# A change to a kernel

A Trainium2 kernel in raw Bass. Each change is traced through the code before it is run; then its result is given, and at the end why.

## The inputs

From the reference program:

~~~python
kernel_name = 'mk_perceiver_d4_seqx_r4_76f787'
~~~

The reference program's inputs, by name, type and shape:

~~~text
x: float32 [1, 128, 256]
ctx_1024: float32 [1, 12544, 256]
mask_BxS2_bf1: bool [1, 12544]
L0_xattn_Wq: float32 [256, 256]
L0_xattn_bq: float32 [256]
L0_xattn_Wk: float32 [256, 256]
L0_xattn_bk: float32 [256]
L0_xattn_Wv: float32 [256, 256]
L0_xattn_bv: float32 [256]
L0_xattn_Wo: float32 [256, 256]
L0_xattn_bo: float32 [256]
L0_attn_W_q: float32 [256, 256]
L0_attn_W_dkv: float32 [256, 64]
L0_attn_W_uk: float32 [64, 256]
L0_attn_W_uv: float32 [64, 256]
L0_attn_W_o: float32 [256, 256]
L0_attn_ln_gamma: float32 [64]
L0_attn_ln_beta: float32 [64]
L0_ffn_w_gate: float32 [768, 256]
L0_ffn_w_up: float32 [768, 256]
L0_ffn_w_down: float32 [256, 768]
L1_xattn_Wq: float32 [256, 256]
L1_xattn_bq: float32 [256]
L1_xattn_Wk: float32 [256, 256]
L1_xattn_bk: float32 [256]
L1_xattn_Wv: float32 [256, 256]
L1_xattn_bv: float32 [256]
L1_xattn_Wo: float32 [256, 256]
L1_xattn_bo: float32 [256]
L1_attn_w_qkv: float32 [256, 3072]
L1_attn_w_out: float32 [1024, 256]
L1_attn_b_out: float32 [256]
L1_attn_ln_gamma: float32 [256]
L1_attn_ln_beta: float32 [256]
L1_ffn_W1: float32 [8, 256, 1024]
L1_ffn_b1: float32 [8, 1024]
L1_ffn_W2: float32 [8, 1024, 256]
L1_ffn_b2: float32 [8, 256]
L1_ffn_Wr: float32 [256, 8]
L1_ffn_br: float32 [8]
L2_xattn_projection: float32 [64, 256]
L2_attn_Wqkv: float32 [16, 256, 48]
L2_attn_bqkv: float32 [16, 48]
L2_attn_Wout: float32 [256, 256]
L2_attn_bout: float32 [256]
L2_ffn_weight: float32 [256, 256]
L2_ffn_bias: float32 [256]
L3_xattn_Wq: float32 [256, 256]
L3_xattn_bq: float32 [256]
L3_xattn_Wk: float32 [256, 256]
L3_xattn_bk: float32 [256]
L3_xattn_Wv: float32 [256, 256]
L3_xattn_bv: float32 [256]
L3_xattn_Wo: float32 [256, 256]
L3_xattn_bo: float32 [256]
L3_xattn_theta: float32 [16]
L3_xattn_gate: float32 [256]
L3_attn_Wq: float32 [256, 256]
L3_attn_bq: float32 [256]
L3_attn_Wk: float32 [256, 256]
L3_attn_bk: float32 [256]
L3_attn_Wv: float32 [256, 256]
L3_attn_bv: float32 [256]
L3_attn_Wo: float32 [256, 256]
L3_attn_bo: float32 [256]
L3_ffn_Wg: float32 [4, 256]
L3_ffn_bg: float32 [4]
L3_ffn_Wi: float32 [1024, 256]
L3_ffn_Wo: float32 [256, 1024]
L3_ffn_A: float32 [4, 4, 256]
L3_ffn_B: float32 [4, 1024, 4]
~~~

## The kernel

This version passes the check below. Parts that the changes do not touch are left out, as marked.

~~~python
from contextlib import ExitStack
import numpy as np
import concourse.bass as bass
from concourse import mybir
ALU = mybir.AluOpType
ACT = mybir.ActivationFunctionType
F32 = mybir.dt.float32
F32R = mybir.dt.float32r
BF16 = mybir.dt.bfloat16
U8 = mybir.dt.uint8
U32 = mybir.dt.uint32
AX_X = mybir.AxisListType.X
P = 128
S = 128
# ... lines 15 to 21 left out
BANK = 512
# ... lines 23 to 63 left out
def constants():
    p = np.arange(P)
    half = DH // 2
    inv_freq = (np.float32(1.0) / np.float32(10000.0) ** (np.arange(half, dtype=np.float32) / np.float32(half)))
    angle = np.arange(S, dtype=np.float32)[None, :] * inv_freq.astype(np.float32)[(p % DH) % half][:, None]
    sign = np.where(p % DH < half, -1.0, 1.0)[:, None]
    high = 390656.0 * 256
    fill = np.where(p == 0, high, np.where(p == 1, 1e8 - high, 0.0))[:, None] * np.ones((1, P))
    made = {
        "identity": np.eye(P), "ones": np.ones((P, P)), "fill": fill,
        "causal": np.where(p[None, :] > p[:, None], NEG, 0.0), "causal_T": np.where(p[:, None] > p[None, :], NEG, 0.0),
        "rope_cos": np.cos(angle), "rope_sin": np.sin(angle) * sign,
        "head16": p[:, None] // 16 == np.arange(8)[None, :], "head32": p[:, None] // 32 == np.arange(4)[None, :],
        "neg_half": np.full((P, 1), -0.5),
        "turned": (p % DH < 2)[:, None],
        "turn_sign": np.where(p % DH == 0, -1.0, np.where(p % DH == 1, 1.0, 0.0))[:, None],
    }
    return np.concatenate([np.asarray(made[n], np.float32) for n, _ in CONSTS], axis=1)
class Order:
    def __init__(self, eng, sem):
        self.eng, self.sem, self.n = eng, sem, 0
    def after(self, ins):
        self.n += 1
        ins.then_inc(self.sem, 1)
        self.eng.wait_ge(self.sem, self.n)
class Layer:
    def __init__(self, net, name):
        self.net, self.nc, self.name = net, net.nc, name
        self.sems = {}
        self.ctx = ExitStack()
    def __getitem__(self, name):
        if name not in self.sems:
            self.sems[name] = self.nc.alloc_semaphore(f"{self.name}_{name}")
        return self.sems[name]
    def sb(self, name, shape, dt=F32):
# ... lines 99 to 104 stand in the diff
    def __exit__(self, *exc):
        self.ctx.close()
        if exc[0] is None:
            self.nc.clear_and_free_semaphores(list(self.sems.values()))
            self.nc.all_engine_barrier()
class Net:
    def __init__(self, nc, ctx, ins):
        self.nc, self.ins = nc, ins
        self.const_at, n = columns(CONSTS)
        self.const_sb = ctx.enter_context(nc.sbuf_tensor("consts", [P, n], F32))
        self.ident_bf = ctx.enter_context(nc.sbuf_tensor("ident_bf", [P, P], BF16))
        self.causal_bf = ctx.enter_context(nc.sbuf_tensor("causal_bf", [P, 4, P], BF16))
        self.causal_T_bf = ctx.enter_context(nc.sbuf_tensor("causal_T_bf", [P, 4, P], BF16))
        self.zeros_bf = ctx.enter_context(nc.sbuf_tensor("zeros_bf", [P, BANK], BF16))
        self.spread = ctx.enter_context(nc.sbuf_tensor("spread", [2 * H, H, 32], F32R))
        self.x = ctx.enter_context(nc.sbuf_tensor("x_rows", [S, D], F32))
        self.kv = ctx.enter_context(nc.sbuf_tensor("feature_sums", [64, D + 1], F32))
        self.turn = ctx.enter_context(nc.sbuf_tensor("turn", [P, 24], F32))
        self.arena = ctx.enter_context(nc.sbuf_tensor("weights", [P, ARENA], F32))
        self.loaded = [nc.alloc_semaphore(f"{n}_weights_loaded") for n in LAYERS]
        self.first_loaded = nc.alloc_semaphore("x_and_consts_loaded")
        self.second_part_loaded = nc.alloc_semaphore("L0_xattn_second_part_loaded")
    def const(self, name):
        a, b = self.const_at[name]
        return self.const_sb[:, a:b]
    def w(self, layer, name, **split):
        at = weights_at(layer)
        a, b = columns(PACKS[layer])[0][name]
        v = self.arena[:, at + a:at + b]
        return v.rearrange("p (c n) -> p c n", **split) if split else v
    def load_weights(self, eng, k):
        if k < len(LAYERS) and LAYERS[k] not in IN_PARTS:
            n, at = columns(PACKS[LAYERS[k]])[1], weights_at(LAYERS[k])
            eng.dma_start(self.arena[:, at:at + n], self.ins[f"pack_{LAYERS[k]}"]).then_inc(self.loaded[k], 16)
# ... lines 139 to 150 left out
    def __init__(self, L, bank=7):
        self.L, self.net, self.bank = L, L.net, bank
# ... lines 153 to 161 left out
        L, x = self.L, self.net.x
# ... lines 163 to 166 left out
        L = self.L
# ... lines 168 to 171 left out
        L = self.L
# ... lines 173 to 178 left out
        L = self.L
# ... lines 180 to 185 left out
        L = self.L
# ... lines 187 to 191 left out
        self.L, self.tag, self.src, self.C, self.dst, self.bank = L, tag, src, C, dst, bank
    def tensor(self, pe, ready, n=1):
        L, C = self.L, self.C
# ... lines 195 to 200 left out
        L, C = self.L, self.C
# ... lines 202 to 214 left out
def project_T(pe, out, xT, W, cols):
    C = W.shape[1]
    for c in range(C):
        last = pe.matmul(out, W[:, c, cols], xT[:, c, :], start=c == 0, stop=c == C - 1, skip_group_check=True)
# ... lines 219 to 223 left out
class SelfAttention:
# ... lines 225 to 227 left out
        self.L, self.dh, self.scale, self.causal, self.units = L, dh, scale, causal, units
# ... lines 229 to 238 left out
    def spread_vector(self, dve, u, qT):
        L, per = self.L, P // self.dh
        if u >= 2:
            dve.wait_ge(L["scores_ready"], u - 1)
        mask = L.net.const("head16" if self.dh == 16 else "head32")
        for b in range(self.blocks):
            last = dve.tensor_tensor(self.q_heads[:, u % 2, b * per:(b + 1) * per, :],
                                     times(qT[:, u * self.blocks + b, :], per), wide(mask, S), ALU.mult)
        last.then_inc(L["q_heads_ready"], 1)
    def scores(self, pe, u):
        L, per, bank = self.L, P // self.dh, u % 2 * 2
        pe.wait_ge(L["q_heads_ready"], u + 1)
        if u >= 2:
            pe.wait_ge(L[self.BANK_FREED], u - 1)
        for g in range(2):
            if self.causal:
                pe.matmul(L.ps[:, bank + g, :], L.net.ident_bf[:, :],
                          L.net.causal_bf[:, :, :].rearrange("p a b -> p (a b)"), start=True, stop=False,
                          skip_group_check=True)
            for h in range(4 * g, 4 * g + 4):
                last = pe.matmul(L.ps[:, bank + g, h % 4 * S:(h % 4 + 1) * S], self.q_heads[:, u % 2, h, :],
                                 self.kT[:, u * self.blocks + h // per, :], start=h % 4 == 0 and not self.causal,
                                 stop=h % 4 == 3, skip_group_check=True)
        last.then_inc(L["scores_ready"], 1)
    def output(self, pe, u):
        L, dh = self.L, self.dh
        pe.wait_ge(L["pT_ready_act"], u + 1)
        pe.wait_ge(L["pT_ready_dve"], u + 1)
        for h in range(self.HEADS):
            at = (u * self.HEADS + h) * dh
            last = pe.matmul(L.ps[:, u % 2 * 2, h * dh:(h + 1) * dh], self.pT[:, u % 2, h, :], self.v[:, at:at + dh],
                             start=h == 0, stop=h == self.HEADS - 1, skip_group_check=True)
        last.then_inc(L["out_in_psum"], 1)
    def tensor(self, pe, meanwhile=None):
# ... lines 273 to 278 stand in the diff
                pe.wait_ge(L["pT_ready_act"], u - 1)
                pe.wait_ge(L["pT_ready_dve"], u - 1)
            for h in range(self.HEADS):
# ... lines 282 to 294 stand in the diff
            if u < self.units:
                act.wait_ge(L["centred"], u + 1)
                p = self.p[:, u % 2, :, :]
                act.activation(p, p, ACT.Exp, scale=self.scale).then_inc(L["p_ready"], 1)
            if u:
                v, b = u - 1, 4 + (u - 1) % 2 * 2
                act.wait_ge(L["pT_in_psum"], v + 1)
                if v >= 2:
                    act.wait_ge(L["out_in_psum"], v - 1)
                act.activation(self.pT[:, v % 2, 0:4, :], L.ps[:, b, :].rearrange("p (h n) -> p h n", h=4),
                               ACT.Copy).then_inc(L["pT_ready_act"], 1)
    def divide(self, dve, u):
        L, dh, width = self.L, self.dh, self.HEADS * self.dh
        dve.wait_ge(L["out_in_psum"], u + 1)
        dve.tensor_tensor(self.out[:, u * width:(u + 1) * width].rearrange("p (h n) -> p h n", n=dh),
                          L.ps[:, u % 2 * 2, 0:width].rearrange("p (h n) -> p h n", n=dh),
                          wide(self.den[:, u % 2, 1, :], dh), ALU.mult).then_inc(L["attended"], 1)
    def vector(self, dve, qT):
        L, o = self.L, self.L.order(dve, "attention_dve")
        for u in range(self.units + 1):
            if u < self.units:
                dve.wait_ge(L["scores_ready"], u + 1)
                o.after(dve.tensor_reduce(self.mx[:, u % 2, :], self.scores_psum(u), AX_X, ALU.max))
                if u >= 2:
                    dve.wait_ge(L["pT_in_psum"], u - 1)
                dve.tensor_tensor(self.p[:, u % 2, :, :], self.scores_psum(u), wide(self.mx[:, u % 2, :], S),
                                  ALU.subtract).then_inc(L["centred"], 1)
                if u + 2 < self.units:
                    self.spread_vector(dve, u + 2, qT)
            if u:
                v, b = u - 1, 5 + (u - 1) % 2 * 2
                den = self.den[:, v % 2, :, :]
                dve.wait_ge(L["p_ready"], v + 1)
                o.after(dve.tensor_reduce(den[:, 0, :], self.p[:, v % 2, :, :], AX_X, ALU.add))
# ... lines 329 to 335 left out
class TransposedSelfAttention(SelfAttention):
    BANK_FREED = "centred"
    def output(self, pe, u):
        L, dh = self.L, self.dh
        pe.wait_ge(L["pT_ready"], u + 1)
        for h in range(self.HEADS):
            at, q = (u * self.HEADS + h) * dh, h % 4 * dh
            last = pe.matmul(L.ps[q:q + dh, 4, h // 4 * S:(h // 4 + 1) * S], self.v[:, at:at + dh],
                             self.pT[:, u % 2, h, :], start=True, stop=True, skip_group_check=True)
        last.then_inc(L["out_in_psum"], 1)
    def tensor(self, pe, features):
        L = self.L
# ... lines 348 to 367 left out
        L = self.L
# ... lines 369 to 387 left out
        L, o = self.L, self.L.order(dve, "attention_dve")
# ... lines 389 to 422 left out
    at, bank, before, used = {}, [], [], {}
# ... lines 424 to 441 left out
class CrossAttention:
    PIECES = 9
    PIECE_OPS = 7
    def __init__(self, L, causal=False, masked=False, turned=False, dequantizing=False):
        self.L, self.net, self.nc, self.dequantizing = L, L.net, L.nc, dequantizing
# ... lines 447 to 493 left out
        L = self.L
# ... lines 495 to 498 left out
    def pack_keys(self, sp, m, quarter):
        L, s = self.L, m % 3
# ... lines 501 to 506 left out
        sp.dma_start(self.k_packed[s][0:32, quarter, :, :].rearrange("p d t -> p (d t)").bitcast(F32),
                     self.k_ring[own, m % K_RING, 0, :, :].rearrange("p d t -> p (d t)").bitcast(F32))\
          .then_inc(L[f"packed{s}_{quarter}"], 16)
        sp.dma_start(self.k_packed[s][32:96, quarter, :, :].rearrange("p d t -> p (d t)").bitcast(F32),
                     self.k_ring[own, m % K_RING, :, :, :].rearrange("p a d t -> p a (d t)").bitcast(F32))\
          .then_inc(L[f"packed{s}_{quarter}"], 16)
    def load_key_mask(self, act, m):
        L, s = self.L, m % 3
# ... lines 515 to 518 left out
        L, s = self.L, n % 2
# ... lines 520 to 525 left out
        L = self.L
# ... lines 527 to 530 left out
        L, tail = self.L, slice(96, P)
# ... lines 532 to 540 left out
        L = self.L
# ... lines 542 to 553 left out
        L = self.L
# ... lines 555 to 561 left out
        L = self.L
# ... lines 563 to 573 left out
        L, ins = self.L, self.net.ins
# ... lines 575 to 610 left out
        L, xnT = self.L, self.norm.xnT
# ... lines 612 to 619 left out
    def pe_project(self, pe, n, part):
        if n >= NCHUNK:
            return
        L, x, (wk, wv) = self.L, self.ctx_halves[n % 3], self.w_halves
# ... lines 624 to 637 left out
        for a, b, e in terms:
            start, stop = (a, b, e) == terms[0], (a, b, e) == terms[-1]
            if part < 2:
                d = part
                last = pe.matmul(L.ps[:, KV_BANK, d * KEYS:(d + 1) * KEYS], wk[:, b, e, d * P:(d + 1) * P],
                                 x[:, a, e, :], start=start, stop=stop, skip_group_check=True)
            else:
                t = part - 2
                last = pe.matmul(L.ps[:, self.v_bank(n), t * D:(t + 1) * D], x[:, a, e, t * P:(t + 1) * P], wv[:, b, e, :],
                                 start=start, stop=stop, skip_group_check=True)
        if part % 2:
            last.then_inc(L["k_in_psum" if part == 1 else "v_in_psum"], 1)
    def pe_batch(self, pe, step, d):
# ... lines 651 to 653 left out
        L, batch, slot, bank = self.L, 2 * n + d, n % K_RING, self.L.ps[:, M_BANK:M_BANK + 4, :]
# ... lines 655 to 660 left out
        for strips in ((0, 1), (2, 3)) if step < LAG else ((0, 1, 2, 3),):
            if batch:
                pe.wait_ge(L["batch_reduced"], 2 * (batch - 1) + strips[-1] // 2 + 1)
            if self.masked:
                for r in strips:
                    own = slice(32 * r, 32 * r + 2)
                    pe.matmul(bank[:, r, :], self.fill_terms[own, :], times(self.fill_rows[n % 2][own, :], 2), start=True,
                              stop=False, tile_position=(32 * r, 0), skip_group_check=True)
            for k in range(2):
                for r in strips:
                    own = slice(32 * r, 32 * r + 32)
                    last = pe.matmul(bank[:, r, k * KEYS:(k + 1) * KEYS], self.q_hi[own, 8 * d + 2 * r + k, :],
                                     self.k_ring[own, slot, 0, d, :], start=not self.masked, stop=not cornered,
                                     tile_position=(32 * r, 0), skip_group_check=True)
                    if k and r % 2 and not cornered:
                        last.then_inc(L["batch_scored"], 1)
        if cornered:
            for r in range(4):
                for k in range(2):
                    last = pe.matmul(bank[:, r, (k + 1) * KEYS - P:(k + 1) * KEYS], self.net.ident_bf[:, :],
                                     self.net.causal_bf[:, 0, :], start=False, stop=True, skip_group_check=True)
# ... lines 682 to 684 left out
        L, bank = self.L, E_BANK[unit]
# ... lines 686 to 689 left out
        elif bank in E_BANKS:
# ... lines 691 to 693 left out
    def pe_unit(self, pe, m, u):
        if not 0 <= m < NCHUNK:
            return
        L, s, half, quarter = self.L, m % 3, u // 4, u % 4
        unit = E_AT["scores", m, u]
        bank = E_BANK[unit]
# ... lines 700 to 704 left out
        if half == 0:
            pe.wait_ge(L[f"packed{s}_{quarter}"], 32 * (m // 3 + 1))
# ... lines 707 to 710 left out
        if cornered:
            pe.matmul(L.ps[:, bank, :], self.net.ident_bf[:, :],
                      self.net.causal_T_bf[:, :, :].rearrange("p a b -> p (a b)"), start=True, stop=False,
                      skip_group_check=True)
        for d in range(DC):
            pair = quarter + 4 * d
            last = pe.matmul(L.ps[:, bank, d * 2 * S:(d + 1) * 2 * S],
                             self.k_packed[s][:, quarter, d, half * P:(half + 1) * P],
                             q[:, 2 * pair:2 * pair + 2, :].rearrange("p h n -> p (h n)"), start=not cornered,
                             stop=True, skip_group_check=True)
        last.then_inc(L["e_filled"], 1)
    def pe_turned(self, pe, b):
        L, unit = self.L, E_AT["turned", b]
# ... lines 724 to 727 left out
    def pe_factor(self, pe, b):
        L, unit = self.L, E_AT["factor", b]
        pe.wait_ge(L["e_drained"], E_AT["turned", b] + 1)
        self.pe_bank_free(pe, unit)
        for i in range(4):
            last = pe.matmul(L.ps[:, E_BANK[unit], i * S:(i + 1) * S],
                             self.net.spread[:, 4 * i:4 * i + 4, :].rearrange("p h n -> p (h n)"),
                             self.stage_T[0:2 * H, :], start=True, stop=True, skip_group_check=True)
        last.then_inc(L["e_filled"], 1)
    def pe_attend(self, pe, m, half):
        if not 0 <= m < NCHUNK:
            return
        L, t = self.L, 2 * m + half
# ... lines 741 to 743 left out
        for h in range(H):
            q, col = h % 4 * 32, h // 4 * S
            at = h % 8 // 2 * 4 + h // 8 * 2 + h % 2
            last = pe.matmul(L.ps[q:q + DH + 1, ACC_BANK, col:col + S], self.v_ring[:, m % V_RING, half, h, :],
                             self.p[t % P_RING][:, at, :], start=False, stop=True, skip_group_check=True)
        last.then_inc(L["tile_attended"], 1)
    def tensor(self, pe):
        L = self.L
# ... lines 752 to 755 left out
        pe.matmul(L.ps[:, ACC_BANK, :], self.net.zeros_bf[:, 0:P], self.net.zeros_bf[:, :], start=True, stop=True,
                  skip_group_check=True)
# ... lines 758 to 834 left out
        L, t, quarter = self.L, 2 * m + u // 4, u % 4
# ... lines 836 to 845 left out
        L = self.L
# ... lines 847 to 856 left out
        L = self.L
# ... lines 858 to 864 left out
        L, unit = self.L, E_AT["turned", b]
# ... lines 866 to 870 left out
        L, unit = self.L, E_AT["factor", b]
# ... lines 872 to 879 left out
        L, net = self.L, self.net
# ... lines 881 to 888 left out
        L = self.L
# ... lines 890 to 897 left out
        L, c = self.L, n % 3
# ... lines 899 to 904 left out
        L = self.L
# ... lines 906 to 911 left out
        L = self.L
# ... lines 913 to 915 left out
        L = self.L
# ... lines 917 to 958 left out
    def gpsimd(self, pool):
        L, ones = self.L, self.net.const("ones")
# ... lines 961 to 975 left out
        def split_keys(n):
# ... lines 977 to 982 left out
            if old >= 0:
                for quarter in range(4):
                    pool.wait_ge(L[f"packed{old % 3}_{quarter}"], 32 * (old // 3 + 1))
# ... lines 986 to 1008 left out
        L = self.L
# ... lines 1010 to 1028 left out
        L, tn = self.L, self.net.turn
# ... lines 1030 to 1041 left out
        L, batch = self.L, 2 * n + d
# ... lines 1043 to 1048 left out
        L, stage, first = self.L, self.stage, b % 2
# ... lines 1050 to 1068 left out
        L, acc = self.L, self.L.ps[:, ACC_BANK, :]
# ... lines 1070 to 1075 left out
        L = self.L
# ... lines 1077 to 1089 left out
        L, net = self.L, self.net
# ... lines 1091 to 1159 left out
        self.L, self.net = L, L.net
    def tensor(self, pe, n, banks):
        name, row_blocks = self.SHAPES[n]
        w = self.net.w(QUANTIZED, name, c=row_blocks)
        for k in range(12):
            r, c = k % row_blocks, k // row_blocks
            last = pe.transpose(self.L.ps[:, banks[k // 4], k % 4 * P:(k % 4 + 1) * P], w[:, r, c * P:(c + 1) * P],
                                self.net.const("identity"))
        last.then_inc(self.L["w_in_psum"], 1)
    def scalar(self, act, n, banks):
        w = self.net.w(QUANTIZED, self.SHAPES[n][0])
        act.wait_ge(self.L["w_in_psum"], n + 1)
        for k in range(3):
            last = act.activation(w[:, k * BANK:(k + 1) * BANK], self.L.ps[:, banks[k], :], ACT.Copy)
        last.then_inc(self.L["w_turned"], 1)
class LatentAttention:
    RANK = 64
    TURNED_IN = ((4, 5, 6), (0, 3, 7), (1, 3, 4))
    def __init__(self, L):
        self.L, self.net, self.norm = L, L.net, NormRows(L)
        sb = L.sb
        self.turned = TurnedWeights(L)
        self.qT, self.kT = sb("qT", [P, DC, S]), sb("kT", [P, DC, S])
        self.turned_part = sb("turned_part", [P, DC, S])
        self.lat = sb("lat", [S, self.RANK])
        self.latT = sb("latT", [self.RANK, S])
        self.lat_stats = sb("lat_stats", [S, 12])
        self.v, self.o = sb("v", [S, D]), sb("o", [S, D])
        self.oT = sb("oT", [P, DC, S])
        self.att = SelfAttention(L, DH, DH ** -0.5, True, 2, self.kT, self.v, self.o)
        self.attended = Transposed(L, "oT", self.o, DC, self.oT, 5)
    def w(self, name, **split):
        return self.net.w(self.L.name, name, **split)
    def sync(self, sp):
        self.net.load_weights(sp, LAYERS.index(self.L.name) + 1)
    def tensor(self, pe):
# ... lines 1196 to 1201 stand in the diff
        for bank, name in ((1, "W_q"), (2, "W_q_swapped")):
            for c in range(DC):
                last = project_T(pe, L.ps[:, bank, c * S:(c + 1) * S], xnT, self.w(name, c=DC),
                                 slice(c * P, (c + 1) * P))
            last.then_inc(L["q_in_psum"], 1)
        pe.wait_ge(L["lat_ready"], 1)
        pe.transpose(L.ps[0:n, 3, 0:S], self.lat[:, :], self.net.const("identity")).then_inc(L["latT_in_psum"], 1)
        pe.wait_ge(L["latT_ready"], 1)
        pe.wait_ge(L["w_turned"], 1)
        for bank, name in ((4, "W_uk"), (5, "W_uk_swapped")):
            for c in range(DC):
                last = pe.matmul(L.ps[:, bank, c * S:(c + 1) * S], self.w(name)[0:n, c * P:(c + 1) * P],
                                 self.latT[:, :], start=c == 0, stop=c == 1, skip_group_check=True)
            last.then_inc(L["k_in_psum"], 1)
        pe.matmul(L.ps[:, 6, 0:D], self.latT[:, :], self.w("W_uv")[0:n, :], start=True, stop=True)\
          .then_inc(L["v_in_psum"], 1)
        self.turned.tensor(pe, 1, self.TURNED_IN[1])
        pe.wait_ge(L["qk_ready"], 2)
        pe.wait_ge(L["v_ready"], 1)
# ... lines 1221 to 1228 stand in the diff
        self.turned.scalar(act, 0, self.TURNED_IN[0])
        act.wait_ge(L["latT_in_psum"], 1)
        act.activation(self.latT[:, :], L.ps[0:self.RANK, 3, 0:S], ACT.Copy).then_inc(L["latT_ready"], 1)
        act.wait_ge(L["v_in_psum"], 1)
        act.activation(self.v[:, :], L.ps[:, 6, 0:D], ACT.Copy).then_inc(L["v_ready"], 1)
        self.turned.scalar(act, 1, self.TURNED_IN[1])
        self.att.scalar(act)
        self.turned.scalar(act, 2, self.TURNED_IN[2])
        self.attended.scalar(act)
    def gpsimd(self, pool):
        L, st = self.L, self.lat_stats
        self.norm.gpsimd(pool)
        pool.wait_ge(L["lat_var_ready"], 1)
        pool.tensor_scalar(st[:, 8:9], st[:, 7:8], 1e-5, None, ALU.add).then_inc(L["lat_rstd_ready"], 1)
        pool.wait_ge(L["lat_rstd_ready"], 1)
        pool.tensor_tensor(st[:, 9:10], st[:, 8:9], self.net.const("neg_half"), ALU.pow)\
            .then_inc(L["lat_rstd_ready"], 1)
    def rotate(self, dve, o, out, banks):
        ps, net = self.L.ps, self.net
        straight = ps[:, banks[0], 0:DC * S].rearrange("p (c n) -> p c n", c=DC)
        swapped = ps[:, banks[1], 0:DC * S].rearrange("p (c n) -> p c n", c=DC)
        o.after(dve.tensor_tensor(self.turned_part[:, :, :], swapped, times(net.const("rope_sin"), DC), ALU.mult))
        o.after(dve.tensor_tensor(out[:, :, :], straight, times(net.const("rope_cos"), DC), ALU.mult))
        return dve.tensor_tensor(out[:, :, :], out[:, :, :], self.turned_part[:, :, :], ALU.add)
    def vector(self, dve):
        L, net, st = self.L, self.net, self.lat_stats
        self.norm.vector(dve)
        net.wait_weights(dve, L.name)
        o = L.order(dve, "latent_dve")
        dve.wait_ge(L["lat_in_psum"], 1)
        o.after(dve.tensor_copy(self.lat[:, :], L.ps[:, 0, 0:self.RANK]))
        o.after(dve.bn_stats(st[:, 0:6], self.lat[:, :]))
        dve.bn_aggr(st[:, 6:8], st[:, 0:6]).then_inc(L["lat_var_ready"], 1)
        dve.wait_ge(L["lat_rstd_ready"], 2)
        o.after(dve.tensor_scalar(self.lat[:, :], self.lat[:, :], st[:, 6:7], st[:, 9:10], ALU.subtract, ALU.mult))
        o.after(dve.tensor_tensor(self.lat[:, :], self.lat[:, :], self.w("ln_gamma"), ALU.mult))
        dve.tensor_tensor(self.lat[:, :], self.lat[:, :], self.w("ln_beta"), ALU.add).then_inc(L["lat_ready"], 1)
        dve.wait_ge(L["q_in_psum"], 2)
        self.rotate(dve, o, self.qT, (1, 2)).then_inc(L["qk_ready"], 1)
        dve.wait_ge(L["qk_ready"], 1)
        for u in range(2):
            self.att.spread_vector(dve, u, self.qT)
        dve.wait_ge(L["k_in_psum"], 2)
        self.rotate(dve, o, self.kT, (4, 5)).then_inc(L["qk_ready"], 1)
        self.att.vector(dve, self.qT)
        dve.wait_ge(L["y_in_psum"], 1)
        o.after(dve.tensor_tensor(net.x[:, :], net.x[:, :], L.ps[:, 6, 0:D], ALU.add))
class CausalAttention:
    def __init__(self, L):
        self.L, self.net, self.norm = L, L.net, NormRows(L)
        sb = L.sb
        self.qT, self.kT = sb("qT", [P, DC, S]), sb("kT", [P, DC, S])
        self.v, self.o = sb("v", [S, D]), sb("o", [S, D])
        self.oT = sb("oT", [P, DC, S])
        self.att = SelfAttention(L, DH, DH ** -0.5, True, 2, self.kT, self.v, self.o)
        self.attended = Transposed(L, "oT", self.o, DC, self.oT, 5)
    def w(self, name, **split):
        return self.net.w(self.L.name, name, **split)
    def sync(self, sp):
        self.net.load_weights(sp, LAYERS.index(self.L.name) + 1)
    def gpsimd(self, pool):
# ... lines 1290 to 1296 stand in the diff
            for c in range(DC):
                at = part * D + c * P
                last = project_T(pe, L.ps[:, 4 + part, c * S:(c + 1) * S], xnT, self.w("Wqk", c=DC),
# ... lines 1300 to 1311 stand in the diff
        self.net.wait_weights(act, L.name)
        act.wait_ge(L["qk_in_psum"], 2)
        for c in range(DC):
            act.activation(self.kT[:, c, :], L.ps[:, 5, c * S:(c + 1) * S], ACT.Identity,
                           bias=self.w("bqk")[:, DC + c:DC + c + 1]).then_inc(L["kT_ready"], 1)
        self.att.scalar(act)
        self.attended.scalar(act)
    def vector(self, dve):
        L, net = self.L, self.net
        self.norm.vector(dve)
        net.wait_weights(dve, L.name)
        o = L.order(dve, "latent_dve")
        dve.wait_ge(L["qk_in_psum"], 1)
        for c in range(DC):
            o.after(dve.tensor_scalar(self.qT[:, c, :], L.ps[:, 4, c * S:(c + 1) * S], self.w("bqk")[:, c:c + 1],
                                      None, ALU.add))
        for u in range(2):
            self.att.spread_vector(dve, u, self.qT)
        dve.wait_ge(L["v_in_psum"], 1)
        dve.tensor_tensor(self.v[:, :], L.ps[:, 6, 0:D], self.w("bv"), ALU.add).then_inc(L["v_ready"], 1)
        self.att.vector(dve, self.qT)
        dve.wait_ge(L["y_in_psum"], 1)
        o.after(dve.tensor_tensor(net.x[:, :], net.x[:, :], L.ps[:, 6, 0:D], ALU.add))
        o.after(dve.tensor_tensor(net.x[:, :], net.x[:, :], self.w("bout"), ALU.add))
class FeatureSums:
    M = 64
    TILES = 7
    CHUNKS = NT // TILES
    SHARES = {"L0_ffn": (0, 3), "L1_attn": (3, 4), "L2_xattn": (7, 7)}
    RING = 4
    def __init__(self, L):
        self.L, self.net = L, L.net
        self.first, self.count = self.SHARES[L.name]
        ring = min(self.RING, self.count)
# ... lines 1346 to 1356 left out
        L, n, c = self.L, self.TILES, i % self.RING
# ... lines 1358 to 1370 left out
    def start(self, pe):
        pe.matmul(self.L.ps[:, 7, :], self.net.zeros_bf[:, 0:P], self.net.zeros_bf[:, :], start=True, stop=True,
                  skip_group_check=True)
    def logits(self, pe, i):
        L, M, c = self.L, self.M, i % self.RING
# ... lines 1376 to 1380 left out
        for k in range(self.TILES):
            for e in range(DC):
                last = pe.matmul(L.ps[:, 6, k * M:(k + 1) * M], self.ctxT[c][:, e, k * P:(k + 1) * P],
                                 self.projection[:, e, :], start=k == 0 and e == 0, stop=e == 1, skip_group_check=True)
        last.then_inc(L["logits_in_psum"], 1)
    def exponents(self, act, i):
        L = self.L
# ... lines 1388 to 1392 left out
    def sums(self, pe, i):
        L, M, c = self.L, self.M, i % self.RING
# ... lines 1395 to 1398 left out
        for k in range(self.TILES):
            last = pe.matmul(L.ps[0:M, 7, 0:D + 1], self.rf[i % 2][:, k * M:(k + 1) * M], self.ctx[c][:, k, :],
                             start=False, stop=True, skip_group_check=True)
        last.then_inc(L["chunk_summed"], 1)
    def add(self, dve):
        L, kv, part = self.L, self.net.kv[:, :], self.L.ps[0:self.M, 7, 0:D + 1]
# ... lines 1405 to 1415 left out
        self.L, self.net, self.norm = L, L.net, NormRows(L, bank=4)
# ... lines 1417 to 1437 left out
        L, st = self.L, self.y_stats
# ... lines 1439 to 1446 left out
        L, xnT, IC = self.L, self.norm.xnT, self.IC
# ... lines 1448 to 1452 left out
        for bank in range(2 * IC // 4):
# ... lines 1454 to 1468 left out
        L = self.L
# ... lines 1470 to 1480 left out
        L, net, st = self.L, self.net, self.y_stats
# ... lines 1482 to 1504 left out
class AbsoluteMaximum:
    def __init__(self, L, scales, bank):
        self.L, self.scales, self.bank = L, scales, bank
    def tensor(self, pe, k):
        L = self.L
        pe.wait_ge(L["row_absmax_ready"], k + 1)
        pe.matmul(L.ps[:, self.bank, 0:P], self.scales[:, k, 0:1].broadcast_to([P, P]), L.net.const("identity"),
                  start=True, stop=True, skip_group_check=True).then_inc(L["absmax_in_psum"], 1)
    def vector(self, dve, o, k, src):
        L, sc = self.L, self.scales
# ... lines 1515 to 1519 left out
    I = 768
    IC = I // P
    def __init__(self, L):
        self.L, self.net, self.norm = L, L.net, NormRows(L)
        sb, I = L.sb, self.I
# ... lines 1525 to 1543 left out
        L, f = self.L, self.features
# ... lines 1545 to 1549 left out
        for bank, name in ((2, "w_up"), (4, "w_gate")):
# ... lines 1551 to 1567 left out
        L, f = self.L, self.features
# ... lines 1569 to 1577 left out
        L = self.L
# ... lines 1579 to 1581 left out
        L, sc = self.L, self.scales
# ... lines 1583 to 1589 left out
        L, net, I = self.L, self.net, self.I
# ... lines 1591 to 1601 left out
        o.after(dve.tensor_scalar(sig, sig, 65535.0, 1.0 / 65536.0, ALU.min, ALU.mult))
        o.after(dve.tensor_tensor(self.gate[:, :], self.gate[:, :], sig, ALU.mult))
        self.quantize(dve, o, 3, self.gate[:, :], self.gate[:, :])
        dve.wait_ge(L["quantized"], 4)
        o.after(dve.tensor_tensor(self.gate[:, :], self.gate[:, :], self.up[:, :], ALU.mult))
        self.quantize(dve, o, 4, self.gate[:, :], self.gate[:, :])
        self.features.add(dve)
        dve.wait_ge(L["y_in_psum"], 1)
        o.after(dve.tensor_tensor(net.x[:, :], net.x[:, :], L.ps[:, 0, 0:D], ALU.add))
    def norm_rows(self, dve):
        self.norm.vector(dve)
        dve.wait_ge(self.L["xn_ready"], 1)
class ExpertLayer:
    E, HID = 8, 1024
    HC = HID // P
    def __init__(self, L):
        self.L, self.net, self.norm = L, L.net, NormRows(L)
        sb, E = L.sb, self.E
        self.W1 = sb("W1", [P, E, DC, self.HID])
        self.W2 = sb("W2", [P, E, self.HC, D])
        self.hT = [sb(f"hT{c}", [P, self.HC, S]) for c in range(2)]
        self.route = sb("route", [S, 8, E])
        self.col = sb("col", [S, 4])
        self.route_T = sb("route_T", [E, S])
    def sync(self, sp):
        L, E, ins = self.L, self.E, self.net.ins
        w1 = ins["experts_W1"].rearrange("e (c p) n -> p e c n", p=P)
        w2 = ins["experts_W2"].rearrange("e (c p) n -> p e c n", p=P)
        for e in range(E):
            sp.dma_start(self.W1[:, e, :, :], w1[:, e, :, :]).then_inc(L[f"W1_loaded{e}"], 16)
            sp.dma_start(self.W2[:, e, :, :], w2[:, e, :, :]).then_inc(L[f"W2_loaded{e}"], 16)
        self.net.load_weights(sp, LAYERS.index(L.name) + 1)
    def gpsimd(self, pool):
# ... lines 1635 to 1641 stand in the diff
        def hidden(e):
            pe.wait_ge(L[f"W1_loaded{e}"], 16)
            if e >= 2:
                pe.wait_ge(L["hidden_ready"], (e - 1) * self.HC)
            for b in range(self.HC):
                last = project_T(pe, L.ps[:, e % 2 * 2 + b // 4, b % 4 * S:(b % 4 + 1) * S], xnT,
                                 self.W1[:, e, :, :], slice(b * P, (b + 1) * P))
                if b % 4 == 3:
                    last.then_inc(L["hidden_in_psum"], 1)
        def output(e):
            pe.wait_ge(L[f"W2_loaded{e}"], 16)
            pe.wait_ge(L["hidden_ready"], (e + 1) * self.HC)
            if e >= 2:
                pe.wait_ge(L["expert_added"], e - 1)
            project(pe, L.ps[:, 4 + e % 2, 0:D], self.hT[e % 2], self.W2[:, e, :, :], slice(0, D))\
                .then_inc(L["expert_in_psum"], 1)
        hidden(0)
        pe.wait_ge(L["route_ready"], 1)
        pe.transpose(L.ps[0:E, 7, 0:S], self.route[:, 3, :], self.net.const("identity"))\
          .then_inc(L["route_T_in_psum"], 1)
        pe.wait_ge(L["route_T_ready"], 1)
        pe.matmul(L.ps[:, 6, 0:D], self.route_T[:, :], self.net.w(L.name, "b2")[0:E, :], start=True, stop=True)\
          .then_inc(L["b2_in_psum"], 1)
        for e in range(E):
            if e + 1 < E:
                hidden(e + 1)
            output(e)
    def scalar(self, act):
        L, E = self.L, self.E
        self.norm.scalar(act)
        self.net.wait_weights(act, L.name)
        act.wait_ge(L["logits_centred"], 1)
        act.activation(self.route[:, 3, :], self.route[:, 3, :], ACT.Exp).then_inc(L["route_exp_ready"], 1)
# ... lines 1675 to 1686 left out
        L, net, E, r = self.L, self.net, self.E, self.route
# ... lines 1688 to 1711 left out
        self.L, self.net, self.turn = L, L.net, L.net.turn
# ... lines 1713 to 1717 left out
        L, tn = self.L, self.turn
# ... lines 1719 to 1724 left out
        L, tn = self.L, self.turn
# ... lines 1726 to 1745 left out
        L, tn, net = self.L, self.turn, self.net
# ... lines 1747 to 1759 left out
        self.L, self.net, self.norm = L, L.net, NormRows(L, bank=4)
# ... lines 1761 to 1775 left out
        L, M, f = self.L, self.M, self.features
# ... lines 1777 to 1796 left out
        L, M, f = self.L, self.M, self.features
# ... lines 1798 to 1805 left out
            f.exponents(act, i)
            if i == 3:
                self.turn.scalar(act)
    def vector(self, dve):
        L, net = self.L, self.net
        self.norm.vector(dve)
        o = L.order(dve, "feature_dve")
        self.turn.vector_angles(dve, o)
        self.turn.vector_factors(dve, o)
        self.features.add(dve)
        dve.wait_ge(L["y_in_psum"], 1)
        o.after(dve.tensor_scalar(self.norm_col[:, 0:1], L.ps[:, 5, D:D + 1], 1e-6, None, ALU.add))
        o.after(dve.reciprocal(self.norm_col[:, 1:2], self.norm_col[:, 0:1]))
        o.after(dve.scalar_tensor_tensor(net.x[:, :], L.ps[:, 5, 0:D], self.norm_col[:, 1:2], net.x[:, :], ALU.mult,
                                         ALU.add))
class Float8Layer:
    MOST = 448.0
    def __init__(self, L):
        self.L, self.net, self.norm = L, L.net, NormRows(L)
        sb = L.sb
        self.scales = sb("scales", [P, 2, 8])
        self.absmax = AbsoluteMaximum(L, self.scales, 1)
        self.work = sb("work", [P, DC * D])
        self.unit = sb("unit", [P, DC * D])
        self.wq = sb("wq", [P, DC * D], BF16)
        self.xq = sb("xq", [P, DC * S], BF16)
        self.y16 = sb("y16", [S, D], BF16)
        self.y = sb("y", [S, D])
    def sync(self, sp):
        self.net.load_weights(sp, LAYERS.index(self.L.name) + 1)
    def gpsimd(self, pool):
        L = self.L
        self.norm.gpsimd(pool)
    def scalar(self, act):
# ... lines 1840 to 1852 stand in the diff
        self.absmax.vector(dve, o, k, src)
        o.after(dve.tensor_scalar(sc[:, k, 2:3], sc[:, k, 1:2], 1e-12, None, ALU.max))
        o.after(dve.reciprocal(sc[:, k, 3:4], sc[:, k, 2:3]))
        o.after(dve.tensor_scalar(sc[:, k, 4:5], sc[:, k, 3:4], self.MOST, self.MOST, ALU.mult, ALU.min))
        o.after(dve.reciprocal(sc[:, k, 5:6], sc[:, k, 4:5]))
        o.after(dve.tensor_scalar(work, src, sc[:, k, 4:5], self.MOST, ALU.mult, ALU.min))
        o.after(dve.tensor_scalar(work, work, -self.MOST, None, ALU.max))
        o.after(dve.tensor_scalar(unit.bitcast(U32), work.bitcast(U32), 0x7F800000, None, ALU.bitwise_and))
        o.after(dve.tensor_scalar(unit, unit, 2.0 ** -6, 1.5 * 2.0 ** 20, ALU.max, ALU.mult))
        o.after(dve.tensor_tensor(work, work, unit, ALU.add))
        dve.tensor_tensor(out, work, unit, ALU.subtract).then_inc(L["quantized"], 1)
    def vector(self, dve):
        L, net, sc = self.L, self.net, self.scales
        self.norm.vector(dve)
        net.wait_weights(dve, L.name)
        o = L.order(dve, "float8_dve")
        self.quantize(dve, o, 0, self.wq[:, :], net.w(L.name, "weight"))
        dve.wait_ge(L["quantized"], 1)
        dve.wait_ge(L["xnT_ready"], 1)
        self.quantize(dve, o, 1, self.xq[:, :], self.norm.xnT[:, :, :].rearrange("p c n -> p (c n)"))
        o.after(dve.tensor_tensor(sc[:, 0, 6:7], sc[:, 0, 5:6], sc[:, 1, 5:6], ALU.mult))
        dve.wait_ge(L["y_in_psum"], 1)
        o.after(dve.scalar_tensor_tensor(self.y[:, :], L.ps[:, 0, 0:D], sc[:, 0, 6:7], net.w(L.name, "bias"),
                                         ALU.mult, ALU.add))
        o.after(dve.tensor_copy(self.y16[:, :], self.y[:, :]))
        o.after(dve.tensor_tensor(net.x[:, :], net.x[:, :], self.y16[:, :], ALU.add))
class LinearAttention:
    def __init__(self, L):
        self.L, self.net, self.norm = L, L.net, NormRows(L)
        sb = L.sb
        self.qkvT = sb("qkvT", [P, 3, DC, S])
        self.small = sb("small", [P, 2, DC, S])
        self.sums = sb("sums", [P, 2, DC])
        self.y = sb("y", [S, D])
    def sync(self, sp):
        self.net.load_weights(sp, LAYERS.index(self.L.name) + 1)
    def gpsimd(self, pool):
# ... lines 1890 to 1896 stand in the diff
            for c in range(DC):
# ... lines 1898 to 1906 stand in the diff
        act.wait_ge(L["small_ready"], 1)
        act.activation(self.small[:, :, :, :], self.small[:, :, :, :], ACT.Exp).then_inc(L["small_exp_ready"], 1)
        act.wait_ge(L["y_ready"], 1)
        act.activation(self.y[:, :], self.y[:, :], ACT.Gelu_apprx_tanh).then_inc(L["gelu_ready"], 1)
    def vector(self, dve):
        L, net, t = self.L, self.net, self.qkvT
        self.norm.vector(dve)
        net.wait_weights(dve, L.name)
        o = L.order(dve, "linear_dve")
        for k in range(3):
            dve.wait_ge(L["qkv_in_psum"], k + 1)
            for c in range(DC):
                o.after(dve.tensor_scalar(t[:, k, c, :], L.ps[:, k, c * S:(c + 1) * S],
                                          net.w(L.name, "bqkv")[:, k * DC + c:k * DC + c + 1], None, ALU.add))
        dve.tensor_scalar(self.small[:, :, :, :], t[:, 0:2, :, :], 0.0, None, ALU.min).then_inc(L["small_ready"], 1)
        dve.wait_ge(L["small_exp_ready"], 1)
        flat = lambda a: a.rearrange("p k c n -> p (k c n)")
        o.after(dve.tensor_scalar(flat(self.small[:, :, :, :]), flat(self.small[:, :, :, :]), -1.0, None, ALU.add))
        o.after(dve.scalar_tensor_tensor(flat(t[:, 0:2, :, :]), flat(t[:, 0:2, :, :]), 0.0,
                                         flat(self.small[:, :, :, :]), ALU.max, ALU.add))
        o.after(dve.tensor_scalar(flat(t[:, 0:2, :, :]), flat(t[:, 0:2, :, :]), 1.0, None, ALU.add))
        o.after(dve.tensor_reduce(self.sums[:, 0, :], t[:, 1, :, :], AX_X, ALU.add))
        o.after(dve.tensor_tensor(t[:, 2, :, :], t[:, 1, :, :], t[:, 2, :, :], ALU.mult))
        o.after(dve.tensor_reduce(self.sums[:, 1, :], t[:, 2, :, :], AX_X, ALU.add))
        for c in range(DC):
            o.after(dve.tensor_scalar(t[:, 1, c, :], t[:, 0, c, :], self.sums[:, 0, c:c + 1], 1e-6, ALU.mult, ALU.add))
        o.after(dve.reciprocal(t[:, 1, :, :], t[:, 1, :, :]))
        for c in range(DC):
            last = dve.scalar_tensor_tensor(t[:, 0, c, :], t[:, 0, c, :], self.sums[:, 1, c:c + 1], t[:, 1, c, :],
                                            ALU.mult, ALU.mult)
        last.then_inc(L["attended"], 1)
        dve.wait_ge(L["y_in_psum"], 1)
        dve.tensor_tensor(self.y[:, :], L.ps[:, 3, 0:D], net.w(L.name, "bo"), ALU.add).then_inc(L["y_ready"], 1)
        dve.wait_ge(L["gelu_ready"], 1)
        o.after(dve.tensor_tensor(net.x[:, :], net.x[:, :], self.y[:, :], ALU.add))
class AdaptedExpertLayer:
    E, HID, R = 4, 1024, 4
    HC = HID // P
    def __init__(self, L):
        self.L, self.net, self.norm = L, L.net, NormRows(L)
        sb, E, F = L.sb, self.E, self.HID
        self.base = sb("base", [S, F])
        self.lowT = sb("lowT", [P, S])
        self.adapted = [sb(f"adapted{c}", [S, F]) for c in range(2)]
        self.weighted = [sb(f"weighted{c}", [S, F]) for c in range(2)]
        self.h = sb("h", [S, F])
        self.hT = sb("hT", [P, self.HC, S])
        self.route = sb("route", [S, 4, E])
        self.ahead = sb("ahead", [S, E, E])
        self.col = sb("col", [S, 4])
        self.h_turned = Transposed(L, "hT", self.h, self.HC, self.hT, 4)
    def w(self, name, **split):
        return self.net.w(self.L.name, name, **split)
    def sync(self, sp):
        pass
    def gpsimd(self, pool):
        L = self.L
        self.norm.gpsimd(pool)
        pool.memset(self.h[:, :], 0.0).then_inc(L["h_summed"], 1)
        for e in range(self.E):
            pool.wait_ge(L["weighted_ready"], e + 1)
            pool.wait_ge(L["h_summed"], e + 1)
            pool.tensor_tensor(self.h[:, :], self.h[:, :], self.weighted[e % 2][:, :], ALU.add)\
# ... lines 1970 to 1976 stand in the diff
        project_T(pe, L.ps[:, 7, 0:S], xnT, self.w("A", c=DC), slice(0, P)).then_inc(L["low_in_psum"], 1)
        for b in range(2):
            project(pe, L.ps[:, 4 + b, :], xnT, self.w("Wi", c=DC), slice(b * BANK, (b + 1) * BANK))\
                .then_inc(L["base_in_psum"], 1)
# ... lines 1981 to 1986 stand in the diff
                last = pe.matmul(L.ps[:, e % 2 * 2 + b, :], self.lowT[rows_e, :],
# ... lines 1988 to 1994 stand in the diff
        L = self.L
        self.norm.scalar(act)
        act.wait_ge(L["low_in_psum"], 1)
        act.activation(self.lowT[:, :], L.ps[:, 7, 0:S], ACT.Copy).then_inc(L["lowT_ready"], 1)
        act.wait_ge(L["logits_centred"], 1)
        act.activation(self.route[:, 1, :], self.route[:, 1, :], ACT.Exp).then_inc(L["route_exp_ready"], 1)
        act.wait_ge(L["base_in_psum"], 2)
        act.activation(self.base[:, :], L.ps[:, 4:6, :].rearrange("p b n -> p (b n)"), ACT.Copy)\
           .then_inc(L["base_ready"], 1)
        act.wait_ge(L["route_ready"], 1)
        for e in range(self.E):
            act.wait_ge(L["adapted_ready"], e + 1)
            if e >= 2:
                act.wait_ge(L["h_summed"], e)
            act.activation(self.weighted[e % 2][:, :], self.adapted[e % 2][:, :], ACT.Relu,
                           scale=self.route[:, 3, e:e + 1]).then_inc(L["weighted_ready"], 1)
        self.h_turned.scalar(act)
    def vector(self, dve):
        L, net, E, r = self.L, self.net, self.E, self.route
        self.norm.vector(dve)
        net.wait_weights(dve, L.name)
        o = L.order(dve, "adapted_dve")
        dve.wait_ge(L["logits_in_psum"], 1)
        o.after(dve.tensor_tensor(r[:, 0, :], L.ps[:, 6, 0:E], self.w("bg"), ALU.add))
        o.after(dve.tensor_reduce(self.col[:, 0:1], r[:, 0, :], AX_X, ALU.max))
        dve.tensor_scalar(r[:, 1, :], r[:, 0, :], self.col[:, 0:1], None, ALU.subtract)\
           .then_inc(L["logits_centred"], 1)
        dve.wait_ge(L["route_exp_ready"], 1)
        o.after(dve.tensor_reduce(self.col[:, 1:2], r[:, 1, :], AX_X, ALU.add))
        o.after(dve.reciprocal(self.col[:, 2:3], self.col[:, 1:2]))
        o.after(dve.tensor_scalar(r[:, 2, :], r[:, 1, :], self.col[:, 2:3], None, ALU.mult))
        o.after(dve.memset(self.ahead[:, :, :], 0.0))
        for e in range(E):
# ... lines 2028 to 2045 left out
def kernel_body(nc, ins, out):
    with ExitStack() as ctx:
        net = Net(nc, ctx, ins)
        with Layer(net, "setup") as L:
            block = L.ctx.enter_context(nc.Block())
            @block.sync
            def _(sp):
# ... lines 2053 to 2056 left out
            def _(pool):
                pool.memset(net.zeros_bf[:, :], 0.0)
# ... lines 2059 to 2081 left out
        with Layer(net, "end") as L:
            block = L.ctx.enter_context(nc.Block())
            @block.sync
            def _(sp):
# ... lines 2086 to 2099 left out
def packed(g):
    def xattn(n, turn):
        w = (lambda a: a) if n == "L0_xattn" else (lambda a: a.T)
        got = {k: rows(w(g(f"{n}_{k}"))) for k in ("Wq", "Wk", "Wv", "Wo")}
# ... lines 2104 to 2141 left out
def laid_out(inputs):
# ... lines 2143 to 2156 left out
    for layer, parts in packed(g).items():
        for name, n in PACKS[layer]:
            assert parts[name].shape == (P, n), (layer, name, parts[name].shape)
        arrays[f"pack_{layer}"] = np.concatenate([parts[name] for name, _ in PACKS[layer]], axis=1)
# ... lines 2161 to 2172 left out
~~~

## The check

Each version is built for the chip and then run in the instruction-level simulator with its race detector on. The run must end, and the outputs must be finite and agree with the reference within bounds. A version can fail by a data race, a semaphore race, a deadlock, NaN or inf, wrong values, a read of memory that it has not written, or a refusal by the build. The simulator fills memory that was never written with NaN and refuses most reads of bytes that still belong to an earlier tile.

## Change 1, to the kernel above

~~~diff
--- before.py
+++ after.py
@@ -99,6 +99,10 @@
         return self.ctx.enter_context(self.nc.sbuf_tensor(f"{self.name}_{name}", shape, dt))
     def order(self, eng, name):
         return Order(eng, self[name])
+    def keep_busy(self, pe, bank, n):
+        for _ in range(n):
+            pe.matmul(self.ps[:, bank, :], self.net.zeros_bf[:, 0:P], self.net.zeros_bf[:, :], start=True, stop=True,
+                      skip_group_check=True)
     def __enter__(self):
         self.ps = self.ctx.enter_context(self.nc.psum_tensor(f"{self.name}_ps", [P, 8, BANK], F32))
         return self
@@ -273,6 +277,7 @@
         L = self.L
         self.scores(pe, 0)
         self.scores(pe, 1)
+        L.keep_busy(pe, 7, 5)
         for u in range(self.units):
             pe.wait_ge(L["p_ready"], u + 1)
             if u >= 2:
@@ -282,13 +287,17 @@
                 last = pe.transpose(L.ps[:, 4 + u % 2 * 2 + h // 4, h % 4 * S:(h % 4 + 1) * S],
                                     self.p[:, u % 2, h, :], L.net.const("identity"))
             last.then_inc(L["pT_in_psum"], 1)
+            L.keep_busy(pe, 7 if u == 0 else 1, 4)
             if u:
                 self.output(pe, u - 1)
                 if u + 1 < self.units:
                     self.scores(pe, u + 1)
         if meanwhile:
             meanwhile()
+        else:
+            L.keep_busy(pe, 1, 8)
         self.output(pe, self.units - 1)
+        L.keep_busy(pe, 1, 2)
     def scalar(self, act):
         L = self.L
         for u in range(self.units + 1):
@@ -1196,6 +1205,7 @@
         L, xnT, n = self.L, self.norm.xnT, self.RANK
         self.turned.tensor(pe, 0, self.TURNED_IN[0])
         self.norm.tensor(pe)
+        L.keep_busy(pe, 0, 3)
         self.net.wait_weights(pe, L.name)
         pe.wait_ge(L["xnT_ready"], 1)
         project(pe, L.ps[:, 0, 0:n], xnT, self.w("W_dkv", c=DC), slice(0, n)).then_inc(L["lat_in_psum"], 1)
@@ -1221,8 +1231,10 @@
         pe.wait_ge(L["w_turned"], 2)
         self.att.tensor(pe, lambda: self.turned.tensor(pe, 2, self.TURNED_IN[2]))
         self.attended.tensor(pe, L["attended"], self.att.units)
+        L.keep_busy(pe, 0, 2)
         self.attended.wait(pe)
         project(pe, L.ps[:, 6, 0:D], self.oT, self.w("W_o", c=DC), slice(0, D)).then_inc(L["y_in_psum"], 1)
+        L.keep_busy(pe, 0, 4)
     def scalar(self, act):
         L = self.L
         self.norm.scalar(act)
@@ -1290,7 +1302,9 @@
         self.norm.gpsimd(pool)
     def tensor(self, pe):
         L, xnT = self.L, self.norm.xnT
+        L.keep_busy(pe, 0, 7)
         self.norm.tensor(pe)
+        L.keep_busy(pe, 0, 3)
         self.net.wait_weights(pe, L.name)
         pe.wait_ge(L["xnT_ready"], 1)
         for part in range(2):
@@ -1300,12 +1314,15 @@
                                  slice(at, at + P))
             last.then_inc(L["qk_in_psum"], 1)
         project(pe, L.ps[:, 6, 0:D], xnT, self.w("Wv", c=DC), slice(0, D)).then_inc(L["v_in_psum"], 1)
+        L.keep_busy(pe, 0, 5)
         pe.wait_ge(L["kT_ready"], DC)
         pe.wait_ge(L["v_ready"], 1)
         self.att.tensor(pe)
         self.attended.tensor(pe, L["attended"], self.att.units)
+        L.keep_busy(pe, 0, 2)
         self.attended.wait(pe)
         project(pe, L.ps[:, 6, 0:D], self.oT, self.w("Wout", c=DC), slice(0, D)).then_inc(L["y_in_psum"], 1)
+        L.keep_busy(pe, 0, 4)
     def scalar(self, act):
         L = self.L
         self.norm.scalar(act)
@@ -1635,7 +1652,9 @@
         self.norm.gpsimd(pool)
     def tensor(self, pe):
         L, xnT, E = self.L, self.norm.xnT, self.E
+        L.keep_busy(pe, 0, 7)
         self.norm.tensor(pe)
+        L.keep_busy(pe, 0, 3)
         self.net.wait_weights(pe, L.name)
         pe.wait_ge(L["xnT_ready"], 1)
         project(pe, L.ps[:, 6, 0:E], xnT, self.net.w(L.name, "Wr", c=DC), slice(0, E)).then_inc(L["logits_in_psum"], 1)
@@ -1840,13 +1859,16 @@
         self.norm.scalar(act)
     def tensor(self, pe):
         L = self.L
+        L.keep_busy(pe, 2, 4)
         self.norm.tensor(pe)
         for k in range(2):
             self.absmax.tensor(pe, k)
+            L.keep_busy(pe, 2, 16 - 4 * k)
         pe.wait_ge(L["quantized"], 2)
         xq = self.xq[:, :].rearrange("p (c n) -> p c n", c=DC)
         project(pe, L.ps[:, 0, 0:D], xq, self.wq[:, :].rearrange("p (c n) -> p c n", c=DC), slice(0, D))\
             .then_inc(L["y_in_psum"], 1)
+        L.keep_busy(pe, 2, 8)
     def quantize(self, dve, o, k, out, src):
         L, sc, n = self.L, self.scales, src.shape[1]
         work, unit = self.work[:, 0:n], self.unit[:, 0:n]
@@ -1890,7 +1912,9 @@
         self.norm.gpsimd(pool)
     def tensor(self, pe):
         L, xnT = self.L, self.norm.xnT
+        L.keep_busy(pe, 4, 7)
         self.norm.tensor(pe)
+        L.keep_busy(pe, 4, 3)
         self.net.wait_weights(pe, L.name)
         pe.wait_ge(L["xnT_ready"], 1)
         for k, name in enumerate(("Wq", "Wk", "Wv")):
@@ -1898,9 +1922,11 @@
                 last = project_T(pe, L.ps[:, k, c * S:(c + 1) * S], xnT, self.net.w(L.name, name, c=DC),
                                  slice(c * P, (c + 1) * P))
             last.then_inc(L["qkv_in_psum"], 1)
+        L.keep_busy(pe, 4, 28)
         pe.wait_ge(L["attended"], 1)
         project(pe, L.ps[:, 3, 0:D], self.qkvT[:, 0, :, :], self.net.w(L.name, "Wo", c=DC), slice(0, D))\
             .then_inc(L["y_in_psum"], 1)
+        L.keep_busy(pe, 4, 10)
     def scalar(self, act):
         L = self.L
         self.norm.scalar(act)
@@ -1970,7 +1996,9 @@
                 .then_inc(L["h_summed"], 1)
     def tensor(self, pe):
         L, xnT, E = self.L, self.norm.xnT, self.E
+        L.keep_busy(pe, 3, 7)
         self.norm.tensor(pe)
+        L.keep_busy(pe, 3, 3)
         self.net.wait_weights(pe, L.name)
         pe.wait_ge(L["xnT_ready"], 1)
         project(pe, L.ps[:, 6, 0:E], xnT, self.w("Wg", c=DC), slice(0, E)).then_inc(L["logits_in_psum"], 1)
@@ -1981,6 +2009,7 @@
         pe.wait_ge(L["lowT_ready"], 1)
         for e in range(E):
             if e >= 2:
+                L.keep_busy(pe, 7, 3)
                 pe.wait_ge(L["adapted_ready"], e - 1)
             rows_e = slice(32 * e, 32 * e + self.R)
             for b in range(2):
@@ -1988,7 +2017,9 @@
                                  self.w("B")[rows_e, b * BANK:(b + 1) * BANK], start=True, stop=True,
                                  tile_position=(32 * e, 0))
             last.then_inc(L["adapter_in_psum"], 1)
+        L.keep_busy(pe, 7, 24)
         self.h_turned.tensor(pe, L["h_summed"], E + 1)
+        L.keep_busy(pe, 7, 2)
         self.h_turned.wait(pe)
         project(pe, L.ps[:, 6, 0:D], self.hT, self.w("Wo", c=self.HC), slice(0, D)).then_inc(L["y_in_psum"], 1)
     def scalar(self, act):
~~~

### Trace

1. The hunks in order:
- `Layer.keep_busy`: n zero matmuls over all 512 columns of one bank of `self.ps`, no semaphore.
- `SelfAttention.tensor`: bank 7 x5 after the scores; per unit x4 in bank 7 (u=0) or bank 1; x8 in bank 1 when there is no `meanwhile`; x2 in bank 1 after the last output.
- `LatentAttention.tensor`: bank 0 x3, x2, x4.
- `CausalAttention.tensor`: bank 0 x7, x3, x5, x2, x4.
- `ExpertLayer.tensor`: bank 0 x7, x3.
- `Float8Layer.tensor`: bank 2 x4, then x16 and x12, then x8.
- `LinearAttention.tensor`: bank 4 x7, x3, x28, x10.
- `AdaptedExpertLayer.tensor`: bank 3 x7, x3; bank 7 x3 for e=2 and 3, x24, x2.

2. Is the helper legal? The stationary operand is `zeros_bf[:, 0:P]`, [128,128] bf16. The moving operand is `zeros_bf[:, :]`, [128,512] bf16. The output is 512 fp32 values in one bank, which is exactly the 2 KiB that the Trainium skill's PSUM page allows one matmul. `zeros_bf` is filled by `pool.memset(net.zeros_bf[:, :], 0.0)` in the setup layer, and a layer's exit ends with `all_engine_barrier()`. `start=True` clears only the named bank's bits. The operands close; what remains is which bank each call overwrites and who may still be reading it.

3. Bank map of `SelfAttention` with units=2 and 8 heads: `scores(0)` uses banks 0 and 1, `scores(1)` banks 2 and 3; transposes of u=0 use 4 and 5, of u=1 use 6 and 7; `output(0)` uses bank 0 and `output(1)` bank 2.

4. Does the bank 7 x5 call hit a live reader? In the latent layer, bank 7 belongs to `TURNED_IN[1] = (0, 3, 7)`, copied out by `self.turned.scalar(act, 1, ...)`. The tensor queue runs `pe.wait_ge(L["w_turned"], 2)` just before `self.att.tensor`, so that copy has ended. The norm's default bank is 7, and `xnT_ready` was waited on earlier. In the causal layer the same `xnT_ready` wait stands. Closed.

5. Unit u=0: wait `p_ready` 1, transposes into 4 and 5, `pT_in_psum` 1, then bank 7 x4. The transposes of u=1 write banks 6 and 7 later on the same engine, and the skill says matmuls start and complete in program order. Nothing reads bank 7 before `pT_in_psum` 2. Closed.

6. Unit u=1: wait `p_ready` 2, transposes into 6 and 7, `pT_in_psum` 2, then bank 1 x4. Is `scores(0)` still being read in bank 1? The DVE's reduce and subtract over unit 0 precede `centred` 1, which ACT waits on before `p_ready` 1, and the tensor queue has that value. Closed. `output(0)` then waits for `pT_ready_act` 1 and `pT_ready_dve` 1 and writes bank 0.

7. After the loop, causal layer: `meanwhile` is None, so bank 1 x8, `output(1)` into bank 2, bank 1 x2. No later reader of bank 1 is printed in that layer, and its earlier one closed in step 6.

8. After the loop, latent layer: `meanwhile` is `lambda: self.turned.tensor(pe, 2, self.TURNED_IN[2])` with `(1, 3, 4)`. For k=0..3 the transposes fill bank 1 with blocks of W_o, k=4..7 fill bank 3, k=8..11 fill bank 4; the last does `then_inc(self.L["w_in_psum"], 1)`, giving 3. The `else` x8 is skipped. `output(1)` follows, then `L.keep_busy(pe, 1, 2)`, which overwrites all of bank 1. Has ACT copied bank 1 out by then?

9. The reader is `self.turned.scalar(act, 2, self.TURNED_IN[2])`: `act.wait_ge(self.L["w_in_psum"], n + 1)` for 3, then k=0 reads `L.ps[:, 1, :]` into the weight columns 0 to 511, then banks 3 and 4, then `w_turned` goes to 3. On the ACT queue this stands after `self.att.scalar(act)`, whose last act is the unit 1 pT copy incrementing `pT_ready_act` to 2.

10. Waits of the tensor queue between the `meanwhile` transposes and the x2 call: only those in `output(1)`, namely `pT_ready_act` 2 and `pT_ready_dve` 2. The first fires on the ACT instruction just before the bank 1 copy, so it does not cover that copy. `pT_ready_dve` says nothing of that ACT copy. No wait on `w_turned` 3 stands there, and `turned.tensor` contains no wait. The calls that could order it, `self.attended.tensor(...)` and `self.attended.wait(pe)`, come after `att.tensor` returns, so after the x2 call.

11. The timing is also close. Once `pT_ready_act` reaches 2, ACT goes to the bank 1 copy of 512 columns while the tensor queue issues 8 short matmuls for `output(1)` and then two 512-column writes to bank 1. The PSUM page states that a TensorE write and a ScalarE read of the same bank and quadrant at once is a collision. If the zeros land first, W_o is partly zero and the result is wrong as well; the unordered pair exists on every schedule.

12. Remaining latent calls. Bank 0 x3 follows the norm and precedes the `W_dkv` projection; `TURNED_IN[0]` holds 4, 5, 6, so nothing is live in 0. Bank 0 x2 after `attended.tensor` depends on `divide(0)` having read bank 0; the body that takes `L["attended"]` and 2 is left out, so its wait cannot be read. Bank 0 x4 follows the projection into bank 6.

13. Causal, bank 0 x7, x3 and x5: `scores(0)` is the first real user and is queued later. Expert: bank 0 before `hidden(0)` on the same queue. Float8: bank 2, while absmax uses 1, the output 0 and the norm 7. Linear: bank 4, with q, k, v, y in 0 to 3 and the norm in 7. These close by disjoint banks or queue order.

14. Adapted: bank 3 calls precede the e=1 adapter write to banks 2 and 3. Bank 7 held the low projection, read by ACT before `lowT_ready`, which is waited on before the loop. `h_turned` starts at bank 4 with 8 blocks, two banks, so 7 is clear.

15. Ranking: the x2 call in bank 1 of the latent layer is unordered against ACT's copy of the turned W_o, certain on every schedule. Zeros in W_o would be a consequence, met later than the race. No deadlock arises, since no semaphore is added or moved. The forecast is a data race on PSUM bank 1 in the latent attention layer.

Verdict before the run: it fails with a data race (chance of passing: 4 in 100).

### Result

The version failed with a data race.

~~~text
PsumBankConflict: PSUM bank conflict (core 0): PE WRITE(L0_attn_ps) and the earlier Activation READ(L0_attn_ps) both use PSUM bank 1, partitions 0-31, and nothing orders them: the earlier instruction is Activation instruction #606 and engine PE is only synchronized with Activation instructions through #605.
Prior Instruction I-9345 : ACT Activation wait:S[L0_attn_w_in_psum]>=3 out=[dt.float32@weights_set+5636:[[9736, 128], [1, 512]]] in=[dt.float32@L0_attn_ps_set+512:[[4096, 128], [1, 512]], 0, 1, 0] func=ActivationFunctionType.Copy 
Current Instruction I-9555 :  PE Matmult out=[dt.float32@L0_attn_ps_set+512:[[4096, 128], [1, 512]]] in=[dt.bfloat16@zeros_bf_set:[[512, 128], [1, 512]], dt.bfloat16@zeros_bf_set:[[512, 128], [1, 128]]] start_tensor_calc=True stop_tensor_calc=True tile_size=(128, 128) tile_position=(0, 0) 
~~~

## Trying a fix

Steps 8 to 10 found this: PE's write is `L.keep_busy(pe, 1, 2)` in `L0_attn`, and Activation #606, waiting for `w_in_psum` 3, reads bank 1; PE is synchronized only through #605. The filler needs a drained bank; `output(1)`'s two waits release bank 7.

~~~diff
--- before.py
+++ after.py
@@ -298,5 +298,5 @@
             L.keep_busy(pe, 1, 8)
         self.output(pe, self.units - 1)
-        L.keep_busy(pe, 1, 2)
+        L.keep_busy(pe, 7, 2)
     def scalar(self, act):
         L = self.L
~~~

Bank 7 last held unit 1's transposes for DVE, and `output(1)` waits for `pT_ready_dve` 2 before the filler. `TURNED_IN[2]` avoids bank 7, the output transposes start in bank 5 and the projection uses bank 6. The count of matmuls stays the same. Two left-out places carry the risk: the DVE copy likely increments `pT_ready_dve` itself, and `attended.tensor` likely waits before the bank 0 filler. A pass is expected. Chance of passing: 90 in 100.

The patched version passed the check.

The run confirms the patched version under the checker, though it was not run on a chip. It cures the fault: both filler matmuls stay, in bank 7, with no wait added and no overlap given up. That `pT_ready_dve` follows the DVE's read of bank 7, and that the output transposes take bank 5 alone and wait before the bank 0 filler, rests on left-out lines; the pass agrees, but tested none of it alone. No other place to mend shows.

## Why change 1 failed

The rule, from the message and the Trainium skill's PSUM page, is that two engines using one bank and quadrant must be ordered. A wait on an earlier ACT instruction does not cover the next one. Before the change, no printed line wrote bank 1 between `meanwhile` and the end of the layer.

A chip could be harmed too: by that page an overlap raises `PSUM_COLLISION` and can return wrong data, and zeros landing first would be copied as weights.

The trace in hindsight. Steps 8 to 10 decided it: they found the bank 1 copy, the wait value 3, and that `pT_ready_act` 2 stops one ACT instruction short.

False: step 8 "blocks of W_o", step 11 "W_o is partly zero" and step 15 "the turned W_o" and "Zeros in W_o". `TurnedWeights` uses `self.net.w(QUANTIZED, self.SHAPES[n][0])` and fills 3 x 512 = 1536 columns, while the latent `W_o` is read as DC x D = 2 x 256 = 512. The name in `SHAPES[2]` is not printed.

Step 12 left open bank 0 x2 against `divide(0)`, because the body of `attended.tensor` is left out; the patched version keeps that call, so the checker finds no fault there. Step 14's two banks for `h_turned` also rest on a left-out body.

To carry over. When dummy matmuls are added to a PSUM bank in a shared routine, check each caller's callback for work it leaves in that bank, and find a wait that covers every earlier reader on another engine, not just the instruction ahead of it, or take a bank whose readers are already covered.
